# A change to a kernel

A Trainium2 kernel in raw Bass. Each change is traced through the code before it is run; then its result is given, and at the end why.

## The inputs

From the reference program:

~~~python
kernel_name = 'mk_adaln_d1_jaxref_r8_c681f4'
~~~

The reference program's inputs, by name, type and shape:

~~~text
L0_attn_x: float32 [8, 512, 128]
L0_attn_w_qkv: float32 [384, 128]
L0_attn_w_out: float32 [128, 128]
L0_attn_b_out: float32 [128]
L0_ffn_k0: bool [256, 512]
L0_ffn_k1: bool [512, 512]
L0_ffn_k2: bool [512, 128]
L0_ffn_s0: float32 []
L0_ffn_s1: float32 []
L0_ffn_s2: float32 []
L0_c: float32 [8, 128]
L0_wmod: float32 [128, 768]
~~~

## The kernel

This version passes the check below. Parts that the changes do not touch are left out, as marked.

~~~python
from contextlib import ExitStack
import numpy as np
import concourse.bass as bass
from concourse import mybir
F32 = mybir.dt.float32
BF16 = mybir.dt.bfloat16
U8 = mybir.dt.uint8
ALU = mybir.AluOpType
ACT = mybir.ActivationFunctionType
AX_X = mybir.AxisListType.X
P = 128
B = 8
S = 512
D = 128
H = 16
HD = D // H
QUAD = 4
NQ = H // QUAD
TB = S // P
HALF = 2 * S
F = 512
KC = F // P
PARTS = 3
NROW = PARTS * PARTS * HD
MROW = 96
EPS = 1e-5
TWO_ONES = float(np.array([0x3F803F80], np.uint32).view(np.float32)[0])
E_DMAS = PARTS + 1
SCALE = HD ** -0.5
PAIR = True
PATHS = "DVDVDVDVDVDVDVDV"
P_RING = 8
F_RING = 2
LAG = 2
def before(kinds, n):
    return sum(PATHS[m] in kinds for m in range(n + 1))
N_A = before("A", H - 1)
N_V = before("V", H - 1)
N_P = N_A + N_V
assert N_P % 2 == 0
MISC = [
    (0, "hT", 1), (1, "q", 1), (2, "k", 1), (3, "h2T", -2), (4, "l0_0", -2), (5, "l0_1", -2), (6, "l0_2", -2),
    (7, "l0_3", -2), (8, "v", 1), (9, "l1_0", -2), (10, "l1_1", -2), (11, "l1_2", -2), (12, "x1", -1),
    (13, "l1_3", -2), (14, "y", -2),
]
LONG = ("l1_0", "l1_1", "l1_2", "l1_3", "y")
STEP = {name: step for step, name, _ in MISC}
MISC_LAST = {
    B - 1: [(0, "h2T", -2), (1, "l0_0", -2), (2, "l0_1", -2), (3, "l0_2", -2), (4, "l0_3", -2), (5, "l1_0", -2),
            (6, "l1_1", -2), (7, "l1_2", -2), (8, "l1_3", -2), (9, "y", -2), (10, "x1", -1), (13, "h2T", -1),
            (14, "l0_0", -1), (15, "l0_1", -1)],
    B: [(0, "l0_2", -2), (0, "l0_3", -2), (6, "l1_0", -2), (7, "l1_1", -2), (8, "x1", -1), (9, "l1_2", -2),
        (10, "h2T", -1), (11, "l1_3", -2), (12, "y", -2)],
    B + 1: [(0, "l0_0", -2), (1, "l0_1", -2), (2, "l0_2", -2), (3, "l0_3", -2), (4, "l1_0", -2), (5, "l1_1", -2),
            (6, "l1_2", -2), (7, "l1_3", -2), (8, "y", -2)],
}
EVENTS = {
    "den_ln": (7, 1), "den_exp": (8, 0), "att": (8, 1, "pool"), "st2": (13, 0), "mv2": (14, 0), "rs2_ln": (14, 1),
    "rs2_exp": (15, 0), "x1n": (15, 0, "pool"),
}
EVENTS_LAST = {
    B - 1: {"st2": (11, 0), "mv2": (11, 1), "rs2_ln": (12, 0), "rs2_exp": (12, 1), "x1n": (12, 1, "dve")},
    B: {"den_ln": (7, 0), "den_exp": (7, 1), "att": (8, 0, "dve"), "st2": (8, 1), "mv2": (9, 0), "rs2_ln": (9, 0),
        "rs2_exp": (9, 0), "x1n": (9, 0, "dve")},
}
def misc_of(b):
    return MISC_LAST.get(b, MISC) if isinstance(b, int) else MISC
def event(b, name):
    return EVENTS_LAST.get(b, {}).get(name, EVENTS[name]) if isinstance(b, int) else EVENTS[name]
def live(beta):
    return not isinstance(beta, int) or 0 <= beta < B
def adaln_block(nc, x, w_qkv, w_out, b_out, k0, k1, k2, s0, s1, s2, c, wmod, out):
    x_t = x.rearrange("b (t p) d -> p (b t) d", p=P)
    parts_q = nc.dram_tensor("parts_q", (NQ, PARTS, QUAD * HD, S), BF16, kind="Internal").ap()
    parts_k = nc.dram_tensor("parts_k", (NQ, PARTS, QUAD * HD, S), BF16, kind="Internal").ap()
    gate_rows = nc.dram_tensor("gate_rows", (B, 3 * D), F32, kind="Internal").ap()
    out_t = out.rearrange("b (t p) d -> p (b t) d", p=P)
    with ExitStack() as ctx:
        def sb(name, shape, dt=F32):
            return ctx.enter_context(nc.sbuf_tensor(name, shape, dt))
        def sem(name):
            return ctx.enter_context(nc.semaphore(name))
        Z = ctx.enter_context(nc.psum_tensor("Z", [P, 2, HALF], F32))
        SA = ctx.enter_context(nc.psum_tensor("SA", [P, 2, S], F32))
        OP = ctx.enter_context(nc.psum_tensor("OP", [P, S], F32))
        MB = ctx.enter_context(nc.psum_tensor("MB", [P, S], F32))
        MB4 = MB[:, :].rearrange("p (t d) -> p t d", t=TB)
        QH = sb("QH", [P, H, S], BF16)
        KH = sb("KH", [P, H, S], BF16)
        prob = sb("prob", [P, P_RING, TB * S])
        cub = sb("cub", [P, F_RING, 2, HALF])
        sq = sb("sq", [P, 2, HALF])
        zc = sb("zc", [P, 2, S])
        Vq = sb("Vq", [P, TB, H, HD, 2])
        Vn = sb("Vn", [P, TB, H, HD])
        SQ = sb("SQ", [P, PARTS, S], BF16)
        SK = sb("SK", [P, PARTS, S], BF16)
# ... lines 98 to 102 left out
        OT = sb("OT", [P, 2, S])
# ... lines 104 to 112 left out
        gB = sb("gB", [P, D])
        x1 = sb("x1", [P, TB, D])
        x1k = sb("x1k", [P, TB, D])
        x1n = sb("x1n", [P, TB, D])
        h2T = sb("h2T", [P, S])
        hid = [sb("hid0", [P, KC, S]), sb("hid1", [P, KC, S])]
        y = sb("y", [P, TB, D])
# ... lines 120 to 131 left out
        rs1 = sb("rs1", [P, TB])
        st2 = sb("st2", [P, TB, 6])
        mv2 = sb("mv2", [P, TB, 2])
        rs2 = sb("rs2", [P, TB])
        epst = sb("epst", [P, 1])
# ... lines 137 to 192 left out
        s_a = sem("s_a")
        s_mx = sem("s_mx")
        s_mt = sem("s_mt")
        s_ms = sem("s_ms")
        s_mp = sem("s_mp")
        s_mrow = [sem(f"s_mrow{g}") for g in range(NQ)]
# ... lines 199 to 214 left out
        s_xn = sem("s_xn")
        s_st2 = sem("s_st2")
        s_mv2 = sem("s_mv2")
        s_ln2 = sem("s_ln2")
        s_rs2 = sem("s_rs2")
        s_x1n = sem("s_x1n")
        s_x1k = sem("s_x1k")
        s_dln = sem("s_dln")
        s_dinv = sem("s_dinv")
        s_att = sem("s_att")
        s_out = sem("s_out")
        def need(eng, s, n):
            if not isinstance(n, int) or n > 0:
                eng.wait_ge(s, n)
        def apart(eng, b):
            if not isinstance(b, int):
                eng.sem_inc(s_apart)
        def z_taken(eng, b, n, h):
            need(eng, s_cv, 2 * H * b + 2 * n + h + 1)
            if h == 0 and PATHS[n] == "A":
                need(eng, s_za, b * N_A + before("A", n))
            if h == 0 and PATHS[n] == "V":
                need(eng, s_zv, b * N_V + before("V", n))
        def cubic_ready(eng, b, n, h):
            need(eng, s_cv, 2 * H * b + 2 * n + h + 1)
            if h == 0 and PATHS[n] != "D":
                need(eng, s_cp, b * N_P + before("AV", n))
        def of_vector(n, h):
            return slice(S if h == 0 and PATHS[n] != "D" else 0, HALF)
        def quad_before(b, n):
            return (b, n // QUAD + 1) if n // QUAD < NQ - 1 else (b + 1, 0)
        tail = [(b, i) for b in (B, B + 1) for i in range(len(misc_of(b)))]
        BANKS = 5
        def bank_of(b, i):
            if not isinstance(b, int) or b < B:
                return MB[:, :], None
            k = tail.index((b, i))
            j = k % BANKS
            return (Z[:, (j - 1) // 2, (j - 1) % 2 * S:((j - 1) % 2 + 1) * S] if j else MB[:, :]), k
        def products_at(b, n):
            return [(name, b + off, bank_of(b, i)[0]) for i, (step, name, off) in enumerate(misc_of(b))
                    if step == n and live(b + off)]
        def batches(body):
            def run(eng):
                for b in range(-1, 3):
                    body(b)
                with eng.Fori(3, B - 2) as b:
                    body(b)
                for b in range(B - 2, B + 2):
                    body(b)
            return run
        def col(i, b):
            return mod[:, i, bass.ds(b, 1)]
        block = ctx.enter_context(nc.Block())
        def pe_setup(pe):
            pe.wait_ge(s_id, 2)
            pe.wait_ge(s_silu, 3)
            nc.tensor.transpose(MB[:, 0:B], c_sil, ident[0:B, 0:B]).then_inc(s_csT, 1)
            pe.wait_ge(ld_w, 3 * 16)
            for i in range(4):
                mm = nc.tensor.transpose(SA[:, 0, i * D:(i + 1) * D], w_rows[:, i, :], ident[:, :])
            mm.then_inc(s_wT, 1)
            pe.wait_ge(s_csil, 1)
            for n, i in enumerate((0, 1, 3, 4)):
                mm = nc.tensor.matmul(MB[:, 64 + n * B:64 + (n + 1) * B], wm[:, i * D:(i + 1) * D], csil,
                                 start=True, stop=True)
            mm.then_inc(s_modp, 1)
            for n, i in enumerate((2, 5)):
                mm = nc.tensor.matmul(SA[0:B, 1, n * D:(n + 1) * D], csil, wm[:, i * D:(i + 1) * D],
                                      start=True, stop=True)
            mm.then_inc(s_gatep, 1)
            pe.wait_ge(s_mod, 1)
            pe.wait_ge(s_wcp, 1)
        def misc_prev(b, i):
            while True:
                i, b = (i - 1, b) if i else (len(misc_of(b - 1)) - 1, b - 1)
                _, name, off = misc_of(b)[i]
                if live(b + off):
                    return name, b + off
                if isinstance(b, int) and b < -2:
                    return None
        def misc_product(pe, b, i, second=False):
            _, name, off = misc_of(b)[i]
            beta = b + off
            if not live(beta):
                return
            if not second:
                k = bank_of(b, i)[1]
                if k is None or k == 0:
                    prev = misc_prev(b, i)
                elif k < BANKS:
                    z_taken(pe, B - 1, H - 1, (k - 1) // 2)
                    prev = None
                else:
                    pb, pi = tail[k - BANKS]
                    prev = misc_of(pb)[pi][1], pb + misc_of(pb)[pi][2]
                if prev:
                    need(pe, s_taken[prev[0]], prev[1] + 1)
            bank = bank_of(b, i)[0]
            bank4 = bank.rearrange("p (t d) -> p t d", t=TB)
            if name == "hT":
                pe.wait_ge(s_xn, beta + 1)
                for t in range(TB):
                    mm = nc.tensor.transpose(bank4[:, t, :], xn[:, t, :], ident[:, :])
            elif name in "qk":
                pe.wait_ge(s_taken["hT"], beta + 1)
                mm = nc.tensor.matmul(bank, (wq if name == "q" else wk)[:, :], hT[:, :], start=True, stop=True)
            elif name == "v":
                for t in range(TB):
                    mm = nc.tensor.matmul(bank4[:, t, :], hT[:, t * P:(t + 1) * P], wv[:, :], start=True, stop=True)
            elif name == "x1":
                pe.wait_ge(s_att, beta + 1)
                pe.wait_ge(s_wog, beta + 1)
                for t in range(TB):
                    mm = nc.tensor.matmul(bank4[:, t, :], num[:, t * P:(t + 1) * P], woG[:, :], start=True, stop=True)
            elif name == "h2T":
                pe.wait_ge(s_x1n, beta + 1)
                for t in range(TB):
                    mm = nc.tensor.transpose(bank4[:, t, :], x1n[:, t, :], ident[:, :])
            elif name[:2] == "l0":
                pe.wait_ge(s_taken["h2T"], beta + 1)
                if isinstance(beta, int) and beta == 0:
                    pe.wait_ge(s_wts, 2)
                    pe.wait_ge(s_W0, 2)
                m = int(name[3])
                mm = nc.tensor.matmul(bank, W0[:, m * P:(m + 1) * P], h2T[:, :], start=True, stop=True)
            elif name[:2] == "l1":
                if not second:
                    for m in range(KC):
                        pe.wait_ge(s_taken[f"l0_{m}"], beta + 1)
                m = int(name[3])
                for kc in range(KC // 2, KC) if second else range(KC // 2):
                    mm = nc.tensor.matmul(bank, W1[:, kc, m * P:(m + 1) * P], hid[0][:, kc, :],
                                          start=(kc == 0), stop=(kc == KC - 1))
                if not second:
                    return
            elif name == "y":
                if not second:
                    pe.wait_ge(s_w2g, beta + 1)
                    for m in range(KC):
                        pe.wait_ge(s_taken[f"l1_{m}"], beta + 1)
                for t in range(TB // 2, TB) if second else range(TB // 2):
                    for kc in range(KC):
                        mm = nc.tensor.matmul(bank4[:, t, :], hid[1][:, kc, t * P:(t + 1) * P], W2G[:, kc, :],
                                              start=(kc == 0), stop=(kc == KC - 1))
                if not second:
                    return
            mm.then_inc(s_made[name], 1)
        def pe_batch(pe, b):
            def scores(b, n, h):
                if n == H:
                    b, n = b + 1, 0
                if not live(b):
                    return
                if n % QUAD == 0 and h == 0:
                    need(pe, s_mrow[n // QUAD], (b + 1) * PARTS * 16)
                if n:
                    z_taken(pe, b, n - 1, h)
                elif not isinstance(b, int) or b:
                    z_taken(pe, b - 1, H - 1, h)
                for t in range(2):
                    k0_ = (2 * h + t) * P
                    mm = nc.tensor.matmul(Z[:, h, t * S:(t + 1) * S], KH[:, n, k0_:k0_ + P], QH[:, n, :],
                                          start=True, stop=True)
                mm.then_inc(s_z, 1)
            def logits(n, qts):
                beta, g = (b, n // QUAD + 2) if n < 8 else (b + 1, n // QUAD - 2)
                if not live(beta):
                    return
                hh = QUAD * g + n % QUAD
                if n == 8 and qts[0] == 0 and isinstance(b, int) and b == -1:
                    pe.wait_ge(s_gate, 1)
                if n % QUAD == 0 and qts[0] == 0:
                    need(pe, s_qk[g], (beta + 1) * E_DMAS * 16)
                for qt in qts:
                    i = 64 * beta + TB * hh + qt
                    need(pe, s_mx, i - 1)
                    if n % QUAD == 0 and qt == TB - 1:
                        need(pe, s_ms, NQ * beta + g)
                    nc.tensor.matmul(SA[:, qt % 2, :], QH[0:MROW, hh, qt * P:(qt + 1) * P], KH[0:MROW, hh, :],
                                     start=True, stop=True).then_inc(s_a, 1)
            def maxima_across(n):
                beta, g = quad_before(b, n)
                if n % QUAD or not live(beta):
                    return
                follows = n != 8 or live(b + 1)
                pe.wait_ge(s_mx, TB * H * beta + TB * QUAD * (g + 1) + (2 if follows else 0))
                nc.tensor.transpose(SA[0:QUAD * TB, 1, 0:P], mx[:, g % 2, :], ident[:, :]).then_inc(s_mt, 1)
            def with_v(n):
                q = (n - LAG) // QUAD - 1
                tb = (n - LAG) % QUAD
                beta, g = (b, q) if q >= 0 else (b - 1, q + NQ)
                if not live(beta):
                    return
                if tb == 0:
                    need(pe, s_p, H * beta + QUAD * g + QUAD)
                    need(pe, s_vq, NQ * beta + g + 1)
                    need(pe, s_ot, NQ * beta + g)
                for j in range(QUAD):
                    hh = QUAD * g + j
                    mm = nc.tensor.matmul(OP[32 * j:32 * j + 2 * HD, :], Vq[:, tb, hh, :, :].rearrange("p d a -> p (d a)"),
                                          prob[:, hh % P_RING, tb * S:(tb + 1) * S],
                                          start=(tb == 0), stop=(tb == TB - 1), skip_group_check=True)
                mm.then_inc(s_pv, 1)
            for n in range(H):
                logits(n, (0, 1))
                with_v(n)
                scores(b, n + 1, 0)
                misc_at(pe, b, n, 0)
                logits(n, (2,))
                maxima_across(n)
# ... lines 426 to 428 left out
        def misc_at(pe, b, n, place):
            for i, m in enumerate(misc_of(b)):
                if m[0] == n and not place:
                    misc_product(pe, b, i)
                elif m[0] == n and m[1] in LONG:
                    misc_product(pe, b, i, second=True)
        @block.tensor
        def _(pe):
            pe_setup(pe)
            batches(lambda b: pe_batch(pe, b))(nc.tensor)
        def act_setup(act):
            nc.scalar.preload_act_table_set("natural_log_exp_and_others")
            act.wait_ge(ld_c, 16)
            nc.scalar.activation(c_exp, c_rows, ACT.Exp, scale=-1.0).then_inc(s_cexp, 1)
            act.wait_ge(s_eps, 1)
            act.wait_ge(s_mv1, 1)
            nc.scalar.activation(rs1[:, :], mv1[:, :, 1], ACT.Ln, bias=epst[:, 0:1]).then_inc(s_ln1, 1)
            act.wait_ge(s_ln1, 1)
            nc.scalar.activation(rs1[:, :], rs1[:, :], ACT.Exp, scale=-0.5).then_inc(s_rs1, 1)
            act.wait_ge(s_mod, 3)
        def act_batch(act, b):
            def from_z(n, h):
                if not live(b):
                    return
                i = 2 * H * b + 2 * n + h
                need(act, s_z, i + 1)
                if h == 0 and PATHS[n] == "A":
                    k = before("AV", n) - 1
                    need(act, s_cp, b * N_P + k - 1)
                    nc.scalar.activation(zc[:, k % 2, :], Z[:, h, 0:S], ACT.Copy).then_inc(s_za, 1)
                part = of_vector(n, h)
                need(act, s_cv, i - 1)
                nc.scalar.activation(sq[:, h, part], Z[:, h, part], ACT.Square).then_inc(s_sq, 1)
            def log_of(n):
                beta, m = (b, n - 1) if n else (b - 1, H - 1)
                if live(beta):
                    cubic_ready(act, beta, m, 0)
                    cubic_ready(act, beta, m, 1)
                    nc.scalar.activation(cub[:, m % F_RING], cub[:, m % F_RING], ACT.Ln, scale=-1.0,
                                         bias=2.0).then_inc(s_ln, 1)
            def exp_of(n):
                beta, m = (b, n - 1) if n else (b - 1, H - 1)
                if live(beta):
                    need(act, s_ln, H * beta + m + 1)
                    if isinstance(beta, int) and beta == 0 and m == 0:
                        act.wait_ge(s_wts, 2)
                        act.wait_ge(s_W0, 2)
                        act.wait_ge(s_gw, 16)
                    need(act, s_pv, QUAD * (NQ * beta + m // QUAD - 1))
                    nc.scalar.activation(prob[:, m % P_RING, :], cub[:, m % F_RING].rearrange("p a n -> p (a n)"),
                                         ACT.Exp, scale=-1.0).then_inc(s_p, 1)
            def misc(n, place):
                def at(step, where, beta):
                    return (n, place) == (step, where) and live(beta)
                for name, beta, bank in products_at(b, n) if place else ():
                    if name == "hT":
                        act.wait_ge(s_made["hT"], beta + 1)
                        need(act, s_made["v"], beta)
                        nc.scalar.activation(hT[:, :], bank, ACT.Identity, scale=col(1, beta), bias=col(0, beta))\
                            .then_inc(s_taken["hT"], 1)
                    if name in "qk":
                        act.wait_ge(s_made[name], beta + 1)
                        need(act, s_parts[name], beta * PARTS * 16)
                        nc.scalar.activation((SQ if name == "q" else SK)[:, 0, :], bank, ACT.Copy,
                                             scale=SCALE if name == "q" else 1.0).then_inc(s_part1, 1)
                    if name == "h2T":
                        act.wait_ge(s_made["h2T"], beta + 1)
                        need(act, s_made["l0_3"], beta)
                        nc.scalar.activation(h2T[:, :], bank, ACT.Identity, scale=col(3, beta), bias=col(2, beta))\
                            .then_inc(s_taken["h2T"], 1)
                if at(*event(b, "den_ln"), b - 1):
                    for g in range(2):
                        act.wait_ge(s_gat[g], b * (NQ // 2) * QUAD * 16)
                    nc.scalar.activation(den, den, ACT.Ln).then_inc(s_dln, 1)
                if at(*event(b, "den_exp"), b - 1):
                    act.wait_ge(s_dln, b)
                    nc.scalar.activation(den, den, ACT.Exp, scale=-1.0).then_inc(s_dinv, 1)
                if at(9, 0, b + 2):
                    act.wait_ge(s_mv1, b + 3)
                    need(act, s_xn, b + 2)
                    nc.scalar.activation(rs1[:, :], mv1[:, :, 1], ACT.Ln, bias=epst[:, 0:1]).then_inc(s_ln1, 1)
                if at(9, 1, b + 2):
                    act.wait_ge(s_ln1, b + 3)
                    nc.scalar.activation(rs1[:, :], rs1[:, :], ACT.Exp, scale=-0.5).then_inc(s_rs1, 1)
                if at(*event(b, "rs2_ln"), b - 1):
                    act.wait_ge(s_mv2, b)
                    need(act, s_x1n, b - 1)
                    nc.scalar.activation(rs2[:, :], mv2[:, :, 1], ACT.Ln, bias=epst[:, 0:1]).then_inc(s_ln2, 1)
                if at(*event(b, "rs2_exp"), b - 1):
                    act.wait_ge(s_ln2, b)
                    nc.scalar.activation(rs2[:, :], rs2[:, :], ACT.Exp, scale=-0.5).then_inc(s_rs2, 1)
# ... lines 520 to 527 left out
        def _(act):
            act_setup(act)
            batches(lambda b: act_batch(act, b))(nc.scalar)
        def dve_setup(dve):
# ... lines 532 to 551 left out
            dve.wait_ge(s_csT, 1)
            nc.vector.tensor_copy(csil, MB[:, 0:B]).then_inc(s_csil, 1)
            dve.wait_ge(s_wT, 1)
            for i, w in enumerate((wq, wk)):
                nc.vector.tensor_copy(w[:, :].rearrange("p (g d j) -> p g d j", g=NQ, d=HD),
                                      SA[:, 0, i * D:(i + 1) * D].rearrange("p (g j d) -> p g d j", g=NQ, d=HD))
            nc.vector.tensor_copy(wv[:, :], SA[:, 0, 2 * D:3 * D])
            nc.vector.tensor_copy(wo[:, :], SA[:, 0, 3 * D:4 * D]).then_inc(s_wcp, 1)
            dve.wait_ge(s_modp, 1)
            M4 = MB[:, 64:64 + 4 * B].rearrange("p (i b) -> p i b", i=4)
            nc.vector.tensor_copy(mod[:, :, :], M4).then_inc(s_mod, 1)
            dve.wait_ge(s_mod, 1)
            for i in (1, 3):
                nc.vector.tensor_scalar(mod[:, i, :], mod[:, i, :], 1.0, None, ALU.add).then_inc(s_mod, 1)
        def dve_gates(dve):
            dve.wait_ge(s_gatep, 1)
            nc.vector.tensor_copy(g_in, SA[0:B, 1, 0:2 * D]).then_inc(s_gate, 1)
            dve.wait_ge(s_gate, 1)
            nc.vector.tensor_scalar(g_sign, g_in, 0.0, 2.0, ALU.is_ge, ALU.mult)
            nc.vector.tensor_scalar(g_abs, g_in, -1.0, None, ALU.mult).then_inc(s_gate, 1)
            dve.wait_ge(s_gate, 2)
            nc.vector.tensor_tensor(g_abs, g_abs, g_in, ALU.max).then_inc(s_gate, 1)
            dve.wait_ge(s_gate, 3)
            nc.vector.tensor_scalar(g_abs, g_abs, 0.25, None, ALU.max)
            nc.vector.tensor_scalar(g_sign, g_sign, -1.0, None, ALU.add).then_inc(s_gate, 1)
            dve.wait_ge(s_gate, 4)
            nc.vector.tensor_tensor(g_sign, g_sign, g_abs, ALU.mult).then_inc(s_gate, 1)
            dve.wait_ge(s_gate, 5)
            dve.wait_ge(ld_s, 4 * 16)
            nc.vector.tensor_scalar(g_row[:, 0:D], g_sign[:, 0:D], 1.0, None, ALU.mult)
            nc.vector.tensor_tensor(g_row[:, D:2 * D], g_sign[:, 0:D], bo8, ALU.mult)
            nc.vector.tensor_scalar(g_row[:, 2 * D:3 * D], g_sign[:, D:2 * D], sv[0:B, 2:3], None, ALU.mult)\
                .then_inc(s_gate, 1)
            nc.vector.tensor_scalar(sv[:, 0:2], sv[:, 0:2], 2.0, None, ALU.mult).then_inc(s_sv, 1)
            nc.vector.memset(OP[:, :], 0.0)
            dve.wait_ge(s_sv, 1)
            dve.wait_ge(ld_k, 3 * 16)
            nc.vector.tensor_tensor(W0[:, :], k0u[:, 0, :], k0u[:, 1, :], ALU.subtract).then_inc(s_W0, 1)
            dve.wait_ge(s_W0, 1)
            nc.vector.tensor_scalar(W0[:, :], W0[:, :], 2.0, None, ALU.mult).then_inc(s_W0, 1)
        def dve_batch(dve, b):
            def from_z(n, h):
                if not live(b):
                    return
                if h == 0 and PATHS[n] == "V":
                    k = before("AV", n) - 1
                    need(dve, s_z, 2 * H * b + 2 * n + 1)
                    need(dve, s_cp, b * N_P + k - 1)
                    nc.vector.tensor_copy(zc[:, k % 2, :], Z[:, h, 0:S]).then_inc(s_zv, 1)
                need(dve, s_sq, 2 * H * b + 2 * n + h + 1)
                need(dve, s_p, H * b + n + 1 - F_RING)
                part = of_vector(n, h)
                nc.vector.scalar_tensor_tensor(cub[:, n % F_RING, h, part], sq[:, h, part], 3.0, Z[:, h, part],
                                               ALU.add, ALU.mult).then_inc(s_cv, 1)
            def maxima(n, qts):
                beta, g = (b, n // QUAD + 2) if n < 8 else (b + 1, n // QUAD - 2)
                if not live(beta):
                    return
                j = n % QUAD
                i = TB * H * beta + TB * (QUAD * g + j) + qts[0]
                need(dve, s_a, i + len(qts))
                if j == 0 and qts[0] == 0:
                    need(dve, s_mt, NQ * beta + g - 1)
                nc.vector.tensor_reduce(mx[:, g % 2, j * TB + qts[0]:j * TB + qts[-1] + 1],
                                        SA[:, qts[0] % 2:qts[-1] % 2 + 1, :], AX_X, ALU.max).then_inc(s_mx, len(qts))
            def take_maxima(n):
                beta, g = quad_before(b, n)
                if n % QUAD or not live(beta):
                    return
                i = NQ * beta + g
                dve.wait_ge(s_mt, i + 1)
                need(dve, s_mp, 4 * i)
                nc.vector.tensor_scalar(ms[:, :], SA[0:QUAD * TB, 1, 0:P], -1.0, -1.0, ALU.mult, ALU.add)\
                    .then_inc(s_ms, 1)
            def relu_of(name, beta, bank):
                layer, m = int(name[1]), int(name[3])
                dve.wait_ge(s_made[name], beta + 1)
                last = "l1_3" if layer == 0 else "y"
                if m == 0:
                    need(dve, s_made[last], beta)
                nc.vector.tensor_scalar(hid[layer][:, m, :], bank, sv[:, layer:layer + 1], 0.0, ALU.mult, ALU.max)\
                    .then_inc(s_taken[name], 1)
            def misc(n, place):
                def at(step, where, beta):
                    return (n, place) == (step, where) and live(beta)
                if n % QUAD == (LAG + QUAD - 1) % QUAD and place == 1:
                    q = (n - LAG) // QUAD - 1
                    beta, g = (b, q) if q >= 0 else (b - 1, q + NQ)
                    if live(beta):
                        i = NQ * beta + g
                        dve.wait_ge(s_pv, QUAD * (i + 1))
                        need(dve, s_gat[g % 2], (2 * beta + g // 2) * QUAD * 16)
                        nc.vector.tensor_copy(OT[:, g % 2, :], OP[:, :]).then_inc(s_ot, 1)
                if at(6, 0, b + 2):
                    dve.wait_ge(s_xa, 16 * (b + 3))
                    for t in range(TB):
                        bn = nc.vector.bn_stats(st1[:, t, :], xa[:, t, :])
                    bn.then_inc(s_st1, 1)
                if at(7, 1, b + 2):
                    dve.wait_ge(s_st1, b + 3)
                    need(dve, s_xn, b + 2)
                    apart(dve, b)
                    for t in range(TB):
                        bn = nc.vector.bn_aggr(mv1[:, t, :], st1[:, t, :])
                    bn.then_inc(s_mv1, 1)
                if at(*event(b, "st2"), b - 1):
                    dve.wait_ge(s_taken["x1"], b)
                    for t in range(TB):
                        bn = nc.vector.bn_stats(st2[:, t, :], x1[:, t, :])
                    bn.then_inc(s_st2, 1)
                if at(*event(b, "mv2"), b - 1):
                    dve.wait_ge(s_st2, b)
                    need(dve, s_x1n, b - 1)
                    apart(dve, b)
                    for t in range(TB):
                        bn = nc.vector.bn_aggr(mv2[:, t, :], st2[:, t, :])
                    bn.then_inc(s_mv2, 1)
                if at(*event(b, "att")[:2], b - 1) and event(b, "att")[2] == "dve":
                    dve.wait_ge(s_dinv, b)
                    nc.vector.tensor_tensor(num, num, den, ALU.mult).then_inc(s_att, 1)
                if at(*event(b, "x1n")[:2], b - 1) and event(b, "x1n")[2] == "dve":
                    dve.wait_ge(s_rs2, b)
                    need(dve, s_made["h2T"], b - 1)
                    for t in range(TB):
                        last = nc.vector.tensor_scalar(x1n[:, t, :], x1[:, t, :], mv2[:, t, 0:1], rs2[:, t:t + 1],
                                                       ALU.subtract, ALU.mult)
                    last.then_inc(s_x1n, 1)
            def take_products(n, long):
                for name, beta, bank in products_at(b, n):
                    if (name in LONG) != long:
                        continue
                    bank4 = bank.rearrange("p (t d) -> p t d", t=TB)
                    if name in "qk":
                        i = "qk".index(name)
                        dve.wait_ge(s_part1, 2 * beta + i + 1)
                        need(dve, s_part3, 2 * (beta - 1) + i + 1)
                        nc.vector.scalar_tensor_tensor(rem[:, i, :], bank, (SCALE, 1.0)[i], (SQ, SK)[i][:, 0, :],
                                                       ALU.mult, ALU.subtract).then_inc(s_taken[name], 1)
                    elif name[0] == "l":
                        relu_of(name, beta, bank)
                    elif name == "x1":
                        dve.wait_ge(s_made["x1"], beta + 1)
                        dve.wait_ge(s_xbg, beta + 1)
                        need(dve, s_x1k, beta)
                        need(dve, s_x1n, beta)
                        nc.vector.tensor_tensor(x1[:, :, :], bank4, xb[:, :, :], ALU.add).then_inc(s_taken["x1"], 1)
                    elif name == "v":
                        dve.wait_ge(s_made["v"], beta + 1)
                        need(dve, s_vq, NQ * beta)
                        nc.vector.tensor_copy(Vn[:, :, :, :].rearrange("p t h d -> p t (h d)"), bank4)\
                            .then_inc(s_taken["v"], 1)
                    elif name == "y":
                        dve.wait_ge(s_made["y"], beta + 1)
                        need(dve, s_x1k, beta + 1)
                        need(dve, s_out, 16 * beta)
                        nc.vector.tensor_tensor(y[:, :, :], bank4, x1k[:, :, :], ALU.add).then_inc(s_taken["y"], 1)
            for n in range(H):
                from_z(n, 0)
                if n:
                    take_products(n - 1, long=True)
                if PAIR and not (isinstance(b, int) and b == -1):
                    maxima(n, (0, 1))
                else:
                    maxima(n, (0,))
                    maxima(n, (1,))
                misc(n, 0)
                from_z(n, 1)
                take_maxima(n)
                if PAIR and n % QUAD and not (isinstance(b, int) and b == -1):
                    maxima(n, (2, 3))
                else:
                    maxima(n, (2,))
                    maxima(n, (3,))
                take_products(n, long=False)
                misc(n, 1)
                if n == 5 and isinstance(b, int) and b == -1:
                    dve_gates(dve)
        @block.vector
        def _(dve):
            dve_setup(dve)
            batches(lambda b: dve_batch(dve, b))(nc.vector)
        def pool_setup(pool):
            nc.gpsimd.memset(ident[:, :], 0.0).then_inc(s_id, 1)
            pool.wait_ge(s_id, 1)
            nc.gpsimd.affine_select(out=ident[:, :], in_=ident[:, :], compare_op=ALU.not_equal, fill=1.0, base=0,
                                    pattern=[[-1, P]], channel_multiplier=1).then_inc(s_id, 1)
            for t in (QH, KH):
                nc.gpsimd.memset(t[:, :, :].bitcast(F32), 0.0).then_inc(s_one, 1)
            pool.wait_ge(s_one, 2)
            nc.gpsimd.memset(KH[MROW:MROW + PARTS, :, :].bitcast(F32), TWO_ONES).then_inc(s_one, 1)
            pool.wait_ge(s_one, 3)
            nc.gpsimd.memset(Vq[:, :, :, :, :], 1.0).then_inc(s_one, 1)
            pool.wait_ge(ld_k, 3 * 16)
            nc.gpsimd.tensor_scalar(W1[:, :, :], k1u, 2.0, -1.0, ALU.mult, ALU.add).then_inc(s_wts, 1)
            nc.gpsimd.tensor_scalar(W2[:, :, :], k2u, 2.0, -1.0, ALU.mult, ALU.add).then_inc(s_wts, 1)
        def pool_batch(pool, b):
            def from_z(n):
                if not live(b) or PATHS[n] == "D":
                    return
                k = before("AV", n) - 1
                if PATHS[n] == "A":
                    need(pool, s_za, b * N_A + before("A", n))
                else:
                    need(pool, s_zv, b * N_V + before("V", n))
                need(pool, s_p, H * b + n + 1 - F_RING)
                zz, cc = zc[:, k % 2, :], cub[:, n % F_RING, 0, 0:S]
                nc.gpsimd.tensor_tensor(cc, zz, zz, ALU.mult).then_inc(s_q1, 1)
                need(pool, s_q1, 2 * (b * N_P + k) + 1)
                apart(pool, b)
                nc.gpsimd.tensor_scalar(cc, cc, 1.0, 3.0, ALU.mult, ALU.add).then_inc(s_q1, 1)
                need(pool, s_q1, 2 * (b * N_P + k) + 2)
                nc.gpsimd.tensor_tensor(cc, cc, zz, ALU.mult).then_inc(s_cp, 1)
            def normalise(beta, src, mv, rs, dst, s_rs, s_free, s_done, free):
                pool.wait_ge(s_rs, beta + 1)
                need(pool, s_free, free)
                apart(pool, beta)
                for t in range(TB):
                    last = nc.gpsimd.tensor_scalar(dst[:, t, :], src[:, t, :], mv[:, t, 0:1], rs[:, t:t + 1],
                                                   ALU.subtract, ALU.mult)
                last.then_inc(s_done, 1)
            def v_in(beta, g):
                if live(beta):
                    i = NQ * beta + g
                    pool.wait_ge(s_taken["v"], beta + 1)
                    need(pool, s_pv, QUAD * (i + 1 - NQ))
                    apart(pool, beta)
                    hs = slice(QUAD * g, QUAD * (g + 1))
                    nc.gpsimd.tensor_copy(Vq[:, :, hs, :, 0], Vn[:, :, hs, :]).then_inc(s_vq, 1)
            def misc(n, place):
                def at(step, where, beta):
                    return (n, place) == (step, where) and live(beta)
                for i, (name, dst) in enumerate((("q", SQ), ("k", SK))):
                    if at(STEP[name] + 1, 0, b + 1):
                        k = 2 * (b + 1) + i + 1
# ... lines 786 to 792 left out
                if n % QUAD == 1 and place == 0:
                    beta, gg = quad_before(b, n - 1)
                    if live(beta):
                        k = 4 * (NQ * beta + gg)
                        pool.wait_ge(s_ms, NQ * beta + gg + 1)
                        need(pool, s_mrow[(gg - 1) % NQ], (beta + (gg > 0)) * PARTS * 16)
                        apart(pool, b)
# ... lines 800 to 819 left out
                if at(6, 1, b - 1):
                    pool.wait_ge(s_gA, 16 * b)
                    need(pool, s_made["x1"], b - 1)
                    nc.gpsimd.tensor_tensor(woG[:, :], wo[:, :], gA[:, 0:D], ALU.mult).then_inc(s_wog, 1)
                if at(6, 1, b - 1):
# ... lines 825 to 830 left out
                if at(0, 0, b - 2) :
                    pool.wait_ge(s_taken["x1"], b - 1)
                    need(pool, s_taken["y"], b - 2)
                    apart(pool, b)
                    nc.gpsimd.tensor_scalar(x1k[:, :, :], x1[:, :, :], 1.0, 0.0, ALU.mult, ALU.add).then_inc(s_x1k, 1)
                if at(*event(b, "x1n")[:2], b - 1) and event(b, "x1n")[2] == "pool":
                    normalise(b - 1, x1, mv2, rs2, x1n, s_rs2, s_made["h2T"], s_x1n, b - 1)
                if (n, place) == (3, 1):
                    v_in(b, 2)
# ... lines 840 to 849 left out
        def _(pool):
            pool_setup(pool)
            batches(lambda b: pool_batch(pool, b))(nc.gpsimd)
        def sp_setup(sp):
            sp.dma_start(xa[:, :, :], x_t[:, 0:TB, :]).then_inc(s_xa, 16)
            sp.dma_start(c_rows, c).then_inc(ld_c, 16)
            sp.dma_start(w_rows[:, 0:3, :], w_qkv.rearrange("(k p) d -> p k d", p=P)).then_inc(ld_w, 16)
            sp.dma_start(wm, wmod).then_inc(ld_w, 16)
            sp.dma_start(w_rows[:, 3, :], w_out).then_inc(ld_w, 16)
            for i, s in enumerate((s0, s1, s2)):
                sp.dma_start(sv[:, i:i + 1], s.partition_broadcast(P)).then_inc(ld_s, 16)
            sp.dma_start(bo8, b_out.partition_broadcast(B)).then_inc(ld_s, 16)
            sp.dma_start(k0u, k0.rearrange("(a p) n -> p a n", p=P)).then_inc(ld_k, 16)
            sp.dma_start(k1u, k1.rearrange("(a p) n -> p a n", p=P)).then_inc(ld_k, 16)
            sp.dma_start(k2u, k2.rearrange("(a p) n -> p a n", p=P)).then_inc(ld_k, 16)
        def sp_need(sp, b, s, n):
            need(sp, s, n)
            apart(sp, b)
        def sp_batch(sp, b):
            for g in range(NQ):
                if g == 0 and live(b - 1):
                    if isinstance(b, int) and b == 1:
                        sp.wait_ge(s_gw, 16)
                    sp_need(sp, b, s_xbg, b - 1)
# ... lines 874 to 877 left out
                if g == 1 and live(b + 1):
                    sp_need(sp, b, s_qk[NQ - 1], (b + 1) * E_DMAS * 16)
                    for i, (src, dst) in enumerate(((SQ, parts_q), (SK, parts_k))):
                        for a in range(PARTS):
                            if a < 2:
                                sp_need(sp, b, s_part3 if a else s_part1, 2 * (b + 1) + i + 1)
                            sp.dma_start(dst[:, a], src[:, a, :]).then_inc(s_parts["qk"[i]], 16)
                beta, gg = (b, NQ - 1) if g == 0 else (b + 1, g - 1)
                if live(beta):
                    sp_need(sp, b, s_z, 2 * QUAD * (NQ * (beta - 1) + gg + 1))
                    if isinstance(beta, int) and beta == 0 and gg == 0:
                        sp.wait_ge(s_one, 3)
                    heads = slice(QUAD * gg, QUAD * gg + QUAD)
                    if g == 1:
                        sp_need(sp, b, s_parts["q"], (beta + 1) * PARTS * 16)
                    for a in range(PARTS):
                        r = a * PARTS * HD
                        rows = parts_q[gg, a].rearrange("(d j) s -> d (j s)", d=HD)
                        sp.dma_start(QH[r:r + PARTS * HD, heads, :], rows.partition_broadcast(PARTS)).then_inc(s_qk[gg], 16)
                    if g == 1:
                        sp_need(sp, b, s_parts["k"], (beta + 1) * PARTS * 16)
                    rows = parts_k[gg].rearrange("c (d j) s -> (c d) (j s)", d=HD)
                    sp.dma_start(KH[0:NROW, heads, :], rows.partition_broadcast(PARTS)).then_inc(s_qk[gg], 16)
                if g == 2 and isinstance(b, int) and b == -1:
                    sp.wait_ge(s_gate, 6)
                    sp.dma_start(gate_rows, g_row).then_inc(s_gw, 16)
# ... lines 904 to 906 left out
                if g == 0 and live(b - 1):
                    sp_need(sp, b, s_taken["x1"], b - 1)
                    sp.dma_start(xb[:, :, :], x_t[:, bass.ds((b - 1) * TB, TB), :]).then_inc(s_xb, 16)
                beta, gg = (b, g + 1) if g < NQ - 1 else (b + 1, 0)
                if live(beta):
                    sp_need(sp, b, s_mp, 4 * (NQ * beta + gg + 1))
                    for a in range(PARTS):
                        sp.dma_start(QH[MROW + a:MROW + a + 1, QUAD * gg:QUAD * gg + QUAD, :], mp[:, a, :])\
                            .then_inc(s_mrow[gg], 16)
                beta, gg = (b, g - 2) if g >= 2 else (b - 1, g + 2)
                if live(beta):
                    sp_need(sp, b, s_ot, NQ * beta + gg + 1)
                    if gg == 0:
                        sp_need(sp, b, s_made["x1"], beta)
                    for j in range(QUAD):
                        r = 32 * gg + HD * j
# ... lines 923 to 927 left out
        def _(sp):
            sp_setup(sp)
            batches(lambda b: sp_batch(sp, b))(nc.sync)
            sp.wait_ge(s_out, 16 * B)
_INS = ["L0_attn_x", "L0_attn_w_qkv", "L0_attn_w_out", "L0_attn_b_out", "L0_ffn_k0", "L0_ffn_k1", "L0_ffn_k2",
        "L0_ffn_s0", "L0_ffn_s1", "L0_ffn_s2", "L0_c", "L0_wmod"]
def kernel(**inputs):
    import numpy as np
    import concourse.bacc as bacc
    from concourse.bass_utils import run_bass_kernel_spmd
    nc = bacc.Bacc("TRN2", target_bir_lowering=False, num_devices=1)
    arrays, args = {}, []
    for name in _INS:
# ... lines 941 to 944 left out
        args.append(nc.dram_tensor(name, a.shape, mybir.dt.from_np(a.dtype), kind="ExternalInput").ap())
    out = nc.dram_tensor("out", (B, S, D), F32, kind="ExternalOutput").ap()
# ... lines 947 to 950 left out
~~~

## The check

Each version is built for the chip and then run in the instruction-level simulator with its race detector on. The run must end, and the outputs must be finite and agree with the reference within bounds. A version can fail by a data race, a semaphore race, a deadlock, NaN or inf, wrong values, a read of memory that it has not written, or a refusal by the build. The simulator fills memory that was never written with NaN and refuses most reads of bytes that still belong to an earlier tile.

## Change 1, to the kernel above

~~~diff
--- before.py
+++ after.py
@@ -27,8 +27,7 @@
 TWO_ONES = float(np.array([0x3F803F80], np.uint32).view(np.float32)[0])
 E_DMAS = PARTS + 1
 SCALE = HD ** -0.5
-PAIR = True
-PATHS = "DVDVDVDVDVDVDVDV"
+PATHS = "DVAVVAAVVAAVDAAV"
 P_RING = 8
 F_RING = 2
 LAG = 2
@@ -47,10 +46,9 @@
 STEP = {name: step for step, name, _ in MISC}
 MISC_LAST = {
     B - 1: [(0, "h2T", -2), (1, "l0_0", -2), (2, "l0_1", -2), (3, "l0_2", -2), (4, "l0_3", -2), (5, "l1_0", -2),
-            (6, "l1_1", -2), (7, "l1_2", -2), (8, "l1_3", -2), (9, "y", -2), (10, "x1", -1), (13, "h2T", -1),
-            (14, "l0_0", -1), (15, "l0_1", -1)],
-    B: [(0, "l0_2", -2), (0, "l0_3", -2), (6, "l1_0", -2), (7, "l1_1", -2), (8, "x1", -1), (9, "l1_2", -2),
-        (10, "h2T", -1), (11, "l1_3", -2), (12, "y", -2)],
+            (6, "l1_1", -2), (7, "l1_2", -2), (8, "l1_3", -2), (9, "x1", -1), (9, "y", -2), (12, "h2T", -1),
+            (13, "l0_0", -1), (13, "l0_1", -1), (14, "l0_2", -1), (14, "l0_3", -1), (15, "l1_0", -1)],
+    B: [(0, "l1_1", -2), (6, "l1_2", -2), (7, "l1_3", -2), (8, "x1", -1), (9, "y", -2), (10, "h2T", -1)],
     B + 1: [(0, "l0_0", -2), (1, "l0_1", -2), (2, "l0_2", -2), (3, "l0_3", -2), (4, "l1_0", -2), (5, "l1_1", -2),
             (6, "l1_2", -2), (7, "l1_3", -2), (8, "y", -2)],
 }
@@ -59,7 +57,7 @@
     "rs2_exp": (15, 0), "x1n": (15, 0, "pool"),
 }
 EVENTS_LAST = {
-    B - 1: {"st2": (11, 0), "mv2": (11, 1), "rs2_ln": (12, 0), "rs2_exp": (12, 1), "x1n": (12, 1, "dve")},
+    B - 1: {"st2": (10, 0), "mv2": (10, 1), "rs2_ln": (11, 0), "rs2_exp": (11, 0), "x1n": (11, 1, "dve")},
     B: {"den_ln": (7, 0), "den_exp": (7, 1), "att": (8, 0, "dve"), "st2": (8, 1), "mv2": (9, 0), "rs2_ln": (9, 0),
         "rs2_exp": (9, 0), "x1n": (9, 0, "dve")},
 }
@@ -243,17 +241,22 @@
             return slice(S if h == 0 and PATHS[n] != "D" else 0, HALF)
         def quad_before(b, n):
             return (b, n // QUAD + 1) if n // QUAD < NQ - 1 else (b + 1, 0)
-        tail = [(b, i) for b in (B, B + 1) for i in range(len(misc_of(b)))]
-        BANKS = 5
+        tail = [(b, i) for b in (B - 1, B, B + 1) for i, (step, _, _) in enumerate(misc_of(b))
+                if b > B - 1 or step > 8]
+        BANKS = 3
         def bank_of(b, i):
-            if not isinstance(b, int) or b < B:
+            if not isinstance(b, int) or (b, i) not in tail:
                 return MB[:, :], None
             k = tail.index((b, i))
-            j = k % BANKS
-            return (Z[:, (j - 1) // 2, (j - 1) % 2 * S:((j - 1) % 2 + 1) * S] if j else MB[:, :]), k
+            return (SA[:, k % BANKS - 1, :] if k % BANKS else MB[:, :]), k
         def products_at(b, n):
             return [(name, b + off, bank_of(b, i)[0]) for i, (step, name, off) in enumerate(misc_of(b))
                     if step == n and live(b + off)]
+        def logits_bank(b, beta, h, qt):
+            pair = (TB * h + qt) // 2
+            if isinstance(b, int) and b == -1 and pair % 3:
+                return Z[:, pair % 3 - 1, :].rearrange("p (t s) -> p t s", t=2)
+            return SA
         def batches(body):
             def run(eng):
                 for b in range(-1, 3):
@@ -303,7 +306,7 @@
                 if k is None or k == 0:
                     prev = misc_prev(b, i)
                 elif k < BANKS:
-                    z_taken(pe, B - 1, H - 1, (k - 1) // 2)
+                    pe.wait_ge(s_ms, NQ * B)
                     prev = None
                 else:
                     pb, pi = tail[k - BANKS]
@@ -368,6 +371,8 @@
                     return
                 if n % QUAD == 0 and h == 0:
                     need(pe, s_mrow[n // QUAD], (b + 1) * PARTS * 16)
+                if isinstance(b, int) and b == 0 and n == 0:
+                    pe.wait_ge(s_mx, 2 * QUAD * TB)
                 if n:
                     z_taken(pe, b, n - 1, h)
                 elif not isinstance(b, int) or b:
@@ -388,10 +393,13 @@
                     need(pe, s_qk[g], (beta + 1) * E_DMAS * 16)
                 for qt in qts:
                     i = 64 * beta + TB * hh + qt
-                    need(pe, s_mx, i - 1)
+                    if isinstance(b, int) and b == -1:
+                        need(pe, s_mx, i // 2 * 2 - 4)
+                    else:
+                        need(pe, s_mx, i - 1)
                     if n % QUAD == 0 and qt == TB - 1:
                         need(pe, s_ms, NQ * beta + g)
-                    nc.tensor.matmul(SA[:, qt % 2, :], QH[0:MROW, hh, qt * P:(qt + 1) * P], KH[0:MROW, hh, :],
+                    nc.tensor.matmul(logits_bank(b, beta, hh, qt)[:, qt % 2, :], QH[0:MROW, hh, qt * P:(qt + 1) * P], KH[0:MROW, hh, :],
                                      start=True, stop=True).then_inc(s_a, 1)
             def maxima_across(n):
                 beta, g = quad_before(b, n)
@@ -613,7 +621,8 @@
                 if j == 0 and qts[0] == 0:
                     need(dve, s_mt, NQ * beta + g - 1)
                 nc.vector.tensor_reduce(mx[:, g % 2, j * TB + qts[0]:j * TB + qts[-1] + 1],
-                                        SA[:, qts[0] % 2:qts[-1] % 2 + 1, :], AX_X, ALU.max).then_inc(s_mx, len(qts))
+                                        logits_bank(b, beta, QUAD * g + j, qts[0])[:, qts[0] % 2:qts[-1] % 2 + 1, :],
+                                        AX_X, ALU.max).then_inc(s_mx, len(qts))
             def take_maxima(n):
                 beta, g = quad_before(b, n)
                 if n % QUAD or not live(beta):
@@ -676,7 +685,7 @@
                         last = nc.vector.tensor_scalar(x1n[:, t, :], x1[:, t, :], mv2[:, t, 0:1], rs2[:, t:t + 1],
                                                        ALU.subtract, ALU.mult)
                     last.then_inc(s_x1n, 1)
-            def take_products(n, long):
+            def take_products(b, n, long):
                 for name, beta, bank in products_at(b, n):
                     if (name in LONG) != long:
                         continue
@@ -708,21 +717,19 @@
             for n in range(H):
                 from_z(n, 0)
                 if n:
-                    take_products(n - 1, long=True)
-                if PAIR and not (isinstance(b, int) and b == -1):
-                    maxima(n, (0, 1))
-                else:
-                    maxima(n, (0,))
-                    maxima(n, (1,))
+                    take_products(b, n - 1, long=True)
+                elif isinstance(b, int) and b == B:
+                    take_products(b - 1, H - 1, long=True)
+                maxima(n, (0, 1))
                 misc(n, 0)
                 from_z(n, 1)
                 take_maxima(n)
-                if PAIR and n % QUAD and not (isinstance(b, int) and b == -1):
+                if n % QUAD:
                     maxima(n, (2, 3))
                 else:
                     maxima(n, (2,))
                     maxima(n, (3,))
-                take_products(n, long=False)
+                take_products(b, n, long=False)
                 misc(n, 1)
                 if n == 5 and isinstance(b, int) and b == -1:
                     dve_gates(dve)
~~~

### Trace

1. The diff, hunk by hunk.
 - `PAIR` is removed. `PATHS` becomes "DVAVVAAVVAAVDAAV" (counts `N_A`, `N_V`, `N_P`; zc slots; s_za, s_zv, s_cp).
 - `MISC_LAST` and `EVENTS_LAST` for b = 7 and 8 are reordered.
 - `tail` now begins at b = 7, step > 8. `BANKS` = 3, and products rotate over MB, SA[:,0], SA[:,1] instead of Z.
 - `logits_bank` spreads logits of b = -1 over SA, Z[:,0], Z[:,1].
 - Products 1 and 2 of the tail wait on `s_ms` ≥ `NQ * B`.
 - `scores` gains `pe.wait_ge(s_mx, 2 * QUAD * TB)` for b = 0, n = 0.
 - `logits` at b = -1 waits s_mx ≥ `i // 2 * 2 - 4`.
 - `maxima` reads through `logits_bank`. `take_products` gets b and a call for (7, 15) at b = 8, and maxima are paired at b = -1 too.

2. PATHS. A stands at 2, 5, 6, 9, 10, 13, 14 (7). V stands at 1, 3, 4, 7, 8, 11, 15 (7). N_P = 14, so the assertion holds and slot parity carries over between batches. Is a zc slot overwritten early? Item k waits s_cp ≥ b*14 + k - 1, so item k-2, the slot's last user, is finished. For k = 0, b = 1 it waits 13, which covers item 12 of batch 0, also slot 0. For an A head, ScalarE copies Z[:,0,0:S], and `z_taken` waits s_za before PE refills it. For a V head s_zv does the same. The ScalarE copy reads the first bank of the half, while the vector product reads S:HALF, another bank. The ScalarE copy is a legal PSUM read, and GpSimd sees only zc in SBUF. This closes.

3. Tail order. At b = 7 the tail is k0 x1(6), k1 y(5), k2 h2T(6), k3 l0_0(6), k4 l0_1, k5 l0_2, k6 l0_3, k7 l1_0(6). At b = 8 it is k8 l1_1(6), k9 l1_2, k10 l1_3, k11 x1(7), k12 y(6), k13 h2T(7). At b = 9 it is k14 to k22, for batch 7. Every product of batches 5, 6 and 7 occurs once, in order.

4. Can the tail meet logits in SA? At b = 7 logits with n ≥ 8 have beta = 8, which is not live, so the last are at n = 7. `maxima_across(8)` at b = 7 waits s_mx ≥ 448 + 64 = 512 (`follows` is false), then transposes into SA[:,1]. `take_maxima(8)` raises s_ms to 32 = `NQ * B`. Products k1 (step 9) and k2 (step 12) wait for exactly that. k0 uses MB and waits for l1_3(5). From k3 on, each waits for s_taken of k-3: k3 for x1(6), k4 for y(5), k5 for h2T(6), k7 for l0_1(6), k13 for l1_3(6), k22 for l1_1(7). The bank reuse is closed.

5. Does the tail starve anything? l1_0(6) is LONG at step 15 of b = 7. Its reader comes from the new `take_products(b - 1, H - 1, long=True)` at b = 8, n = 0, with b = 7 passed, so the bank is SA[:,0] on both sides. k10 at step 7 of b = 8 waits for that reader. Events at b = 7: x1 is taken at n = 9, st2 (10,0), mv2 (10,1), rs2 at (11,0), x1n at (11,1), h2T on PE at step 12. Each follows its producer in vector and ScalarE order. The ScalarE loop that calls `misc` is among the lines left out, so nothing is rested on it.

6. Banks at b = -1. Heads are 0..7 at n = 8..15, and pair = 2*head + qt//2. Pair 0 goes to SA, 1 to Z[:,0], 2 to Z[:,1], 3 to SA again. PE's wait for pair p is s_mx ≥ 2p - 4, meaning pairs up to p-3 were reduced. For i = 6 (pair 3) it waits 2: pair 0 is free. For i = 30 (pair 15) it waits 26: pair 12 is free. The vector side calls `logits_bank` with `QUAD * g + j`, the same head, so both agree.

7. Does the transpose at n = 12 collide? It waits s_mx ≥ 16 + 2 = 18, so pairs 0..8 are reduced. Head 4, qt 2 is pair 9, which goes to SA[:,0], while the transpose goes to SA[:,1]. Head 4, qt 3 goes to SA[:,1] and waits s_ms ≥ 1. This holds. The setup contents of SA[:,1] are guarded by `s_gate` ≥ 1 at n = 8.

8. Z now has logits in it when scores of batch 0 begin, which the new wait is to guard. Where is that wait in PE's stream? The printed order for each n is:
 `logits(n, (0, 1))`, `with_v(n)`, `scores(b, n + 1, 0)`, `misc_at(pe, b, n, 0)`, `logits(n, (2,))`, `maxima_across(n)`.
 At b = -1, n = 15, `scores(b, 16, 0)` meets `if n == H: b, n = b + 1, 0`, giving b = 0, n = 0, which is live. It waits s_mrow[0] ≥ 48 (quad 0's maxima, taken at n = 12), then s_mx ≥ 2*4*4 = 32.

9. How high can s_mx be there? It is raised by `maxima` with `len(qts)`: 4 per head. Heads 0..6 give 28. Head 7 is at n = 15: `maxima(15, (0, 1))` waits s_a ≥ 30 and raises s_mx to 30. The remaining two come from `maxima(15, (2, 3))`, where i = 30 and the wait is s_a ≥ 32.

10. Who supplies s_a 31 and 32? They are the logits of head 7, qt 2 and qt 3. `logits(15, (2,))` is printed after `scores(b, n + 1, 0)` on the same PE stream. PE has issued 30 logits and is blocked. Could qt 3 be issued earlier in the lines left out (426 to 428)? They follow `maxima_across`, still after the wait, and qt 2 alone is already printed behind it.

11. Could something else lift s_mx? Every printed increment is in `maxima`. The next maxima (b = 0, head 8) sit behind `maxima(15, (2, 3))` in the vector program, and behind `from_z(0, 0)`, which needs s_z from the blocked scores. The old wait pattern (`need(pe, s_mx, i - 1)`) also counts from zero, so no setup increment offsets the 32. The cycle is: PE waits s_mx ≥ 32, the vector engine waits s_a ≥ 32, and PE holds the matmuls that would raise s_a.

12. Weighing: paths, tail rotation and event moves close on their waits, as does the bank sharing at b = -1. The guard of Z asks for two maxima whose logits PE issues later. This is met in the first batch pass, depends on no timing, and precedes the whole tail. No race was found before it. The forecast is a standstill with s_mx at 30.

Verdict before the run: it deadlocks (chance of passing: 3 in 100).

### Result

The version deadlocked.

~~~text
DeadlockException: Deadlock detected!
simulate(): machine quiescent with 22 timeline(s) still parked — deadlock:
  core 0 I-147: parked on SemWait { wait: SyncWait { sync_type: semaphore, id: 139, ant_name: Some("s_mx"), wait_mode: sem_ge_imm, wait_value: Some(32), wait_reg: None }, receive_overhead_ns: 29 }
  core 0 I-2968: parked on SemWait { wait: SyncWait { sync_type: semaphore, id: 128, ant_name: Some("s_z"), wait_mode: sem_ge_imm, wait_value: Some(1), wait_reg: None }, receive_overhead_ns: 8 }
  core 0 I-4746: parked on SemWait { wait: SyncWait { sync_type: semaphore, id: 138, ant_name: Some("s_a"), wait_mode: sem_ge_imm, wait_value: Some(32), wait_reg: None }, receive_overhead_ns: 11 }
  core 0 I-6641: parked on SemWait { wait: SyncWait { sync_type: semaphore, id: 131, ant_name: Some("s_zv"), wait_mode: sem_ge_imm, wait_value: Some(1), wait_reg: None }, receive_overhead_ns: 35 }
[cut]
~~~

## Trying a fix

Steps 8 to 11 found this fault. The parked `s_mx` wait for 32 is PE's in `scores`, the `s_a` wait for 32 is `maxima(15, (2, 3))`, and the `s_z` wait for 1 lacks those scores. Pair 15 lies in SA, so Z[:,0] needs 28 and Z[:,1] needs 30.

~~~diff
--- before.py
+++ after.py
@@ -373,5 +373,5 @@
                     need(pe, s_mrow[n // QUAD], (b + 1) * PARTS * 16)
                 if isinstance(b, int) and b == 0 and n == 0:
-                    pe.wait_ge(s_mx, 2 * QUAD * TB)
+                    pe.wait_ge(s_mx, 2 * QUAD * TB - 4 + 2 * h)
                 if n:
                     z_taken(pe, b, n - 1, h)
~~~

Half 0 waits for pairs 0 to 13, whose logits precede n = 15. Half 1 waits for pair 14, whose logits are issued by `logits(15, (0, 1))`. Neither needs pair 15, and both cover the last logits in their half of Z. The later waits still count the full 32 through `s_mx` at 31. The risk is a second fault in the new paths or the tail, which the early standstill hid; their waits close when recounted. Chance of passing: 83 in 100.

The patched version passed the check.

The run confirms that 28 and 30 end the standstill and that nothing else in the simulated program fails; the patched version was not run on a chip. The patch cures the fault: each half waits only for the last logits in its own part of Z, and no part of the change is given up. The h = 1 call of `scores` is in the left-out lines, so its place is not shown. Those lines come after `logits(15, (0, 1))`, and its wait for 30 needs no logits beyond those. No other printed wait needs mending.

## Why change 1 failed

The rule comes from the code: a wait must not need an increment that depends on later work of the same in-order stream. The kernel before change 1 had neither this wait nor logits in Z, so PE could issue batch 0's first scores ahead of head 7's last logits. A chip would hang too; the Trainium skill's page "Debugging Trainium Hangs" lists unsatisfiable semaphore waits as a cause.

The trace in hindsight. The forecast was right. Steps 8 to 11 decided it, and the predicted standstill fits the parked waits. Step 1 has a false detail: it says that `EVENTS_LAST` is changed for b = 7 and 8, but the diff changes only its `B - 1` entry, and the `B` entry stands as before. Step 11 is inexact in "`from_z(0, 0)`, which needs s_z", which is true only indirectly. PATHS[0] is "D", so the vector engine waits there on s_sq ≥ 1, which ScalarE raises after its own s_z wait; the chain still leads to the blocked scores. Steps 5 and 10 touched left-out lines, but the verdict did not rest on them. The patched version's pass agrees with the closures on tail rotation, zc slots and bank sharing, as far as the simulator shows.

To carry over. When a semaphore wait is added or moved, or its count changes, find its place in the engine's own stream and count the increments possible before it. Where the wait guards a buffer, check too that the count covers the last earlier user of the part about to be written. It may count more than that, as long as nothing it counts depends on work behind the wait in the same stream.
